# A change to a kernel

A Trainium2 kernel in raw Bass. Each change is traced through the code before it is run; then its result is given, and at the end why.

## The inputs

From the reference program:

~~~python
kernel_name = 'mk_gnn_ffn_d2_gnn_r16_f87fe8'
~~~

The reference program's inputs, by name, type and shape:

~~~text
x: float32 [3125, 256]
src: int32 [50000]
dst: int32 [50000]
edge_attr_64: float32 [50000, 64]
L0_gnn_W_message: float32 [320, 256]
L0_gnn_mlp_W0: float32 [256, 256]
L0_gnn_mlp_b0: float32 [256]
L0_gnn_mlp_W1: float32 [256, 256]
L0_gnn_mlp_b1: float32 [256]
L0_gnn_mlp_W2: float32 [256, 256]
L0_gnn_mlp_b2: float32 [256]
L0_gnn_ln_aggr_scale: float32 [256]
L0_gnn_ln_aggr_bias: float32 [256]
L0_gnn_ln_out_scale: float32 [256]
L0_gnn_ln_out_bias: float32 [256]
L0_ffn_gate_w: float32 [256, 16]
L0_ffn_gate_b: float32 [16]
L0_ffn_w1: float32 [16, 256, 512]
L0_ffn_b1: float32 [16, 512]
L0_ffn_w2: float32 [16, 512, 256]
L0_ffn_b2: float32 [16, 256]
L0_ffn_gamma: float32 [256]
L0_ffn_beta: float32 [256]
L1_gnn_W_self: float32 [256, 256]
L1_gnn_W_neigh: float32 [256, 256]
L1_ffn_router_w: float32 [8, 256]
L1_ffn_w1: float32 [8, 256, 256]
L1_ffn_b1: float32 [8, 256]
L1_ffn_w2: float32 [8, 256, 256]
L1_ffn_b2: float32 [8, 256]
~~~

## The kernel

This version passes the check below. Parts that the changes do not touch are left out, as marked.

~~~python
from contextlib import ExitStack
from itertools import groupby
import numpy as np
import concourse.bass as bass
from concourse import mybir
P = 128
F32 = mybir.dt.float32
BF16 = mybir.dt.bfloat16
I32 = mybir.dt.int32
U32 = mybir.dt.uint32
ALU = mybir.AluOpType
ACT = mybir.ActivationFunctionType
AX_X = mybir.AxisListType.X
ds = bass.ds
TU = 5
GC = 4
GU = 2
HR = 4
HOTS = 3
ER = 5
BLOCKS = 4
# ... lines 22 to 27 stand in the diff
WINDOW = 80
MORE_GROUPS = (10, 8)
MORE_LOW = (336, 580)
MORE_W = 304
MORE_SPAN = 13
def build(nc, a, out):
    N, D = a["x"].shape
    E_N, DE = a["edge_attr_64"].shape
    T = -(-N // P)
    NPAD = T * P
    LAST = N - (T - 1) * P
    IT = T // TU
    assert IT * TU == T and D == 256
    GE = GC * P
    NG = -(-E_N // GE)
    GI = NG // GU
    assert GI * GU == NG and NG <= P
    E_LAST = E_N - (NG - 1) * GE
    P_LAST = E_LAST // GC
    assert P_LAST * GC == E_LAST
# ... lines 48 to 54 stand in the diff
    MW = T * MORE_SPAN
    TG = DENSE_GROUPS + sum(MORE_GROUPS)
    NS1 = NG - TG
    assert IT > 2 and 2 * AW <= 512 and DW <= 512 and GC * TG <= 512 and TG <= P
    assert MW <= 512 and MORE_W <= 512 and MORE_SPAN >= SPAN
    def groups_above(node):
        return NG * (1.0 - (max(node, 0) / N) ** 0.5)
    class Plan:
        def __init__(self, sequence, groups_by, starts, nodes, lowest=0):
            self.sequence, self.groups_by, self.starts, self.nodes, self.lowest = sequence, groups_by, starts, nodes, lowest
            self.sum_steps = len(groups_by) - 1
            self.gathered = [o for o, g in enumerate(sequence) if g >= DENSE_GROUPS]
            assert len(sequence) == groups_by[-1] == len(set(sequence))
            self.needs = [min(self.groups_before(u), self.covering(t)) for t, u in zip(nodes, starts)]
        def covering(self, t):
            last = NG - int(groups_above(t * P - WINDOW) + 2)
            if t <= DENSE_TILES or t < self.lowest or last not in self.sequence:
                return len(self.sequence)
            return 1 + max(o for o, g in enumerate(self.sequence) if g >= last)
        def groups_of(self, u):
            return range(self.groups_by[u], self.groups_by[u + 1]) if u < self.sum_steps else range(0)
        def groups_before(self, u):
            return self.groups_by[min(u, self.sum_steps)]
# ... lines 78 to 94 stand in the diff
        nodes = [1, 0] + list(range(T - 1, 11, -1)) + [3, 11, 2, 10, 9, 5, 4, 8, 7, 6]
        assert sorted(nodes) == list(range(T))
        needs = [min(NS1, int(groups_above(t * P - WINDOW) + 2)) if t >= MORE_TILE else 0 for t in nodes]
        steps = nodes.index(8)
        by = [0]
        for u in range(1, steps + 1):
            by.append(min(NS1, max(by[-1] + 1, needs[u], round(NS1 * u / steps))))
        return Plan(list(range(NG - 1, TG - 1, -1)), by, list(range(T)), nodes, MORE_TILE)
    MORE_TILE = (MORE_LOW[-1] + MORE_W - 1) // P
    plan1 = late_plan()
    STEPS1 = plan1.sum_steps
    assert plan0.sum_steps == STEPS0 and plan1.groups_by[-1] == NS1
    assert all(p.groups_of(u) for p in (plan0, plan1) for u in range(p.sum_steps))
    def base_limit(g):
        if g < DENSE_GROUPS:
            return min(plan0.base_limit(n) for n in range(DENSE_GROUPS))
# ... lines 111 to 123 stand in the diff
            second = min(max(n - FIRST_PASS_BY, 0), PASSES_BY - FIRST_PASS_BY) / (PASSES_BY - FIRST_PASS_BY)
            return round(PIECES // 2 * first) + round(PIECES // 2 * second)
        return range(by(u), by(u + 1))
    CHUNKS = len(MORE_GROUPS)
    LATE_UNITS = [sum(MORE_GROUPS[:c]) * GC for c in range(CHUNKS + 1)]
    UNITS_BY = (0, 6, 11)
    PIECES_BY = ((6, 14), (14, 19))
    def spread(items, first, end, u):
        def by(n):
            return round(len(items) * min(max(n - first, 0), end - first) / (end - first))
        return items[by(u):by(u + 1)]
    def late_units_of(u):
        return [v for c in range(CHUNKS) for v in spread(range(LATE_UNITS[c], LATE_UNITS[c + 1]), UNITS_BY[c], UNITS_BY[c + 1], u)]
    def late_pieces_of(u):
        return [i for c in range(CHUNKS) for i in spread(range(c * K2 * IT, (c + 1) * K2 * IT), *PIECES_BY[c], u)]
    def parts(of_step, q):
        return of_step[q:q + 1] if q < 3 else of_step[3:]
    def late_join_at(u, q):
        last = parts(late_pieces_of(u), q - 1) if q else parts(late_pieces_of(u - 1), 3)
        return [i // IT for i in last if i % IT == IT - 1]
    def joins_before(u):
        return sum(len(late_join_at(w, q)) for w in range(u) for q in range(4))
    def chunks_for(tile):
        return max([c + 1 for c in range(CHUNKS) if MORE_LOW[c] < (tile + 1) * P and tile * P < MORE_LOW[c] + MORE_W], default=0)
    assert all(joins_before(u) >= K2 * chunks_for(t) for t, u in zip(plan1.nodes, plan1.starts))
    assert all(t >= MORE_TILE or MORE_LOW[-1] + MORE_W <= (MORE_TILE + 1) * P for t in plan1.nodes)
    assert max(MORE_LOW) + MORE_W <= NPAD and UNITS_BY[1] <= PIECES_BY[0][0] and UNITS_BY[2] <= PIECES_BY[1][0]
    def passes_before(u):
        return 2 if u >= PASSES_BY else 1 if u >= FIRST_PASS_BY else 0
    E0, _, F0 = a["L0_ffn_w1"].shape
    E1, _, F1 = a["L1_ffn_w1"].shape
    def n_blocks(experts):
        most = 2 * N // P + experts
        return most
    NB0, NB1 = -(-n_blocks(E0) // BLOCKS) * BLOCKS, -(-n_blocks(E1) // BLOCKS_LATE) * BLOCKS_LATE
    XS_ROWS = NB0 * P
    NO_ROW = 2 * NPAD
    n_dram = nc.dram_tensor("n_rows", [NPAD, D], F32, kind="Internal").ap()
    token_dram = nc.dram_tensor("token_rows", [NPAD, D], F32, kind="Internal").ap()
    hs_dram = nc.dram_tensor("sparse_rows", [NPAD, D], F32, kind="Internal").ap()
    ys_dram = nc.dram_tensor("expert_out", [XS_ROWS, D], F32, kind="Internal").ap()
    placed_dram = nc.dram_tensor("placed_rows", [2 * NPAD, D], F32, kind="Internal").ap()
    with ExitStack() as ctx:
# ... lines 167 to 171 left out
        def sem(name):
            step_sems.append(nc.alloc_semaphore(name=name))
# ... lines 174 to 189 left out
        before = sb("before", [P, P])
# ... lines 191 to 235 left out
        adj = sb("adj", [P, T, DW + SPAN], F32, c_adj)
        with ExitStack() as c1:
# ... lines 238 to 253 left out
            span_col, room_col, low_col, wide_col, off_col = (sb(f"dense_{n}", [P, 1], F32, c1) for n in ("span", "room", "low", "wide", "off"))
# ... lines 255 to 286 left out
            assert 0 < G_MAIN < NG - 1 and 0 < X_MAIN < LAST
            block = c1.enter_context(nc.Block())
            @block.sync
            def _(sp):
# ... lines 291 to 294 left out
                    load_x(p, TU)
                load_x(IT - 1, TU - 1)
                sp.wait_ge(s_pad, 1)
                sp.dma_start(X[0:X_MAIN, T - 1, :], a["x"][(T - 1) * P:(T - 1) * P + X_MAIN, :]).then_inc(x_in[IT - 1], 16)
                sp.dma_start(X[X_MAIN:LAST, T - 1, :], a["x"][(T - 1) * P + X_MAIN:N, :]).then_inc(x_in[IT - 1], 16)
                small = [(b1r0[:], a["L0_ffn_b1"].rearrange("e (j p) -> (e j) p", p=P)),
                         (b1r1[:], a["L1_ffn_b1"].rearrange("e (j p) -> (e j) p", p=P)),
                         (router_rows[:], a["L1_ffn_router_w"]),
                         (bmr[3 * K2:4 * K2, :], a["L0_gnn_ln_aggr_scale"].rearrange("(k p) -> k p", p=P)),
                         (bmr[4 * K2:5 * K2, :], a["L0_gnn_ln_aggr_bias"].rearrange("(k p) -> k p", p=P))]
                for l in range(3):
                    small.append((bmr[K2 * l:K2 * l + K2, :], a[f"L0_gnn_mlp_b{l}"].rearrange("(k p) -> k p", p=P)))
                for to, src in small:
                    sp.dma_start(to, src).then_inc(s_rows, 16)
                assert len(small) == N_ROWS
                for p in range(IT):
                    sp.wait_ge(s_na, p + 1)
                    if p == IT - 1:
                        sp.wait_ge(s_nm, 1)
                    t = p * TU
                    sp.dma_start(n_dram[t * P:(t + TU) * P, :].rearrange("(t p) d -> p t d", p=P), NR[:, t:t + TU, :]).then_inc(s_n, 16)
                sp.wait_ge(s_n, 16 * IT)
            @block.gpsimd
            def _(pool):
                nc.gpsimd.memset(srci[:], 0)
                nc.gpsimd.memset(dsti[:], -1)
                nc.gpsimd.memset(X[:, T - 1, :], 0.0).then_inc(s_pad, 1)
                nc.gpsimd.memset(eps5[:], 1e-5)
                nc.gpsimd.memset(eps6[:], 1e-6)
                nc.gpsimd.memset(ident[:], 0.0)
                nc.gpsimd.memset(ones[:], 1.0)
                nc.gpsimd.memset(before[:], 1.0)
                nc.gpsimd.iota(iota_i[:], [[1, P]], base=0, channel_multiplier=0)
                nc.gpsimd.iota(offi[:], [[P, T]], base=0, channel_multiplier=0)
                nc.gpsimd.iota(iterations_left[:], [[-1, IT]], base=IT - 1, channel_multiplier=0)
                nc.gpsimd.iota(rowid[:], [[P, T]], base=0, channel_multiplier=1)
                at = 0
                for most, same in groupby(base_limit(g) for g in range(NG)):
                    n = len(list(same))
                    nc.gpsimd.memset(limit[0:1, at:at + n], float(most))
                    at += n
# ... lines 336 to 343 stand in the diff
                nc.gpsimd.iota(iota_ai[:], [[1, MW]], base=0, channel_multiplier=0)
                nc.gpsimd.memset(rel_tab[:], -1.0).then_inc(s_pc, 1)
                pool.wait_ge(s_pc, 1)
                nc.gpsimd.affine_select(out=ident[:], in_=ident[:], compare_op=ALU.not_equal, fill=1.0,
                                        base=0, pattern=[[-1, P]], channel_multiplier=1)
                nc.gpsimd.affine_select(out=before[:], in_=before[:], compare_op=ALU.is_gt, fill=0.0,
                                        base=0, pattern=[[1, P]], channel_multiplier=-1)
                for k in range(len(kinds) - 1, 0, -1):
                    if k < len(kinds) - 1:
                        pool.wait_ge(s_pc, len(kinds) - k)
                    for j, col in enumerate(cols):
                        if kinds[k - 1][j + 1] != kinds[k][j + 1]:
                            last = nc.gpsimd.affine_select(out=col[:], in_=col[:], compare_op=ALU.is_ge, fill=float(kinds[k - 1][j + 1]),
                                                           base=-kinds[k][0], pattern=[[0, 1]], channel_multiplier=1)
                    if k > 1:
                        last.then_inc(s_pc, 1)
                nc.gpsimd.tensor_copy(iota_w[:], iota_i[:])
                nc.gpsimd.tensor_copy(win_off[:], offi[:])
                nc.gpsimd.tensor_scalar(row_1[:], rowid[:], 1.0, None, ALU.add)
                for k in range(2):
                    nc.gpsimd.tensor_scalar(place_1[:, :, k], rowid[:], 2.0, float(k + 1), ALU.mult, ALU.add)
                nc.gpsimd.tensor_scalar(row_far[:], rowid[:], float(N), FAR, ALU.is_ge, ALU.mult).then_inc(s_cst, 1)
                nc.gpsimd.tensor_copy(iota_at[:], iota_ai[:])
                for h in range(3):
                    for w in range(0, WIN, WIN // 4):
                        nc.gpsimd.memset(sumT[:, h, w:w + WIN // 4], 0.0)
                dense_dst = dstf[0:TG, :].rearrange("g (c e) -> g c e", c=GC)
                pool.wait_ge(s_pt, 1)
                nc.gpsimd.tensor_copy(low_f[:], low_i[:])
                nc.gpsimd.tensor_copy(at_f[:], high_i[:]).then_inc(s_pt, 1)
                pool.wait_ge(s_pt, 2)
                nc.gpsimd.tensor_scalar(at_f[:], at_f[:], span_col[0:TG, 0:1], None, ALU.mult).then_inc(s_pt, 1)
                pool.wait_ge(s_dn, 1)
                nc.gpsimd.tensor_tensor(rel_f[:], dense_dst, tile_min[:].unsqueeze(2).to_broadcast([TG, GC, P]), ALU.subtract).then_inc(s_pt, 1)
                pool.wait_ge(s_pt, 4)
                nc.gpsimd.tensor_tensor(at_f[:], at_f[:], rel_f[:].rearrange("g c e -> g (c e)"), ALU.add).then_inc(s_tab, 1)
            @block.scalar
            def _(act):
                act.wait_ge(s_pad, 1)
                for tab, name in ((srci, "src"), (dsti, "dst")):
# ... lines 384 to 627 left out
        class Sums:
            def __init__(self, tag, c, rows_dram, with_edges, GR, plan):
                self.rows_dram, self.with_edges, self.halves, self.plan = rows_dram, with_edges, 3 if with_edges else 2, plan
                self.GR, self.groups, self.gathers = GR, len(plan.sequence), len(plan.gathered)
# ... lines 632 to 644 left out
            def load_edges(self, sp, o):
                g, s = self.plan.sequence[o], o % ER
# ... lines 647 to 653 left out
            def gather(self, pool, n):
                g, s = self.plan.sequence[self.plan.gathered[n]], n % self.GR
# ... lines 656 to 661 left out
            def products(self, pe, o):
                h, e = o % HR, o % ER
                n = self.plan.gathered.index(o) if o in self.plan.gathered else None
                r = n % self.GR if n is not None else None
                pe.wait_ge(self.hot_ready, o + 1)
                if self.with_edges:
                    pe.wait_ge(self.edges_in[e], (o // ER + 1) * 16)
                if n is not None:
                    pe.wait_ge(self.gathered[r], (n // self.GR + 1) * 16 * GC)
                if o >= 2:
                    pe.wait_ge(self.added, o - 1)
                if n is not None:
                    for half in range(self.halves):
                        for k in range(GC):
                            rows = self.EA[:, e, k, :] if half == 2 else self.G[:, r, k, half * P:(half + 1) * P]
                            last = nc.tensor.matmul(self.ps[o % 2][0:rows.shape[1], half * P:half * P + WINDOW], rows, self.OH[:, h, k, 0:WINDOW],
                                                    start=(k == 0), stop=(k == GC - 1))
                else:
                    for k in range(GC):
                        last = nc.tensor.matmul(self.ps[o % 2][0:DE + 1, 0:NARROW], self.EA[:, e, k, :], self.OH[:, h, k, 0:NARROW],
                                                start=(k == 0), stop=(k == GC - 1))
                last.then_inc(self.summed, 1)
            def hot(self, dve, o):
                if o >= self.groups:
# ... lines 686 to 689 left out
                nc.vector.tensor_tensor(
                    self.OH[:, o % HR, :, 0:w], iota_w[:, 0:w].unsqueeze(1).to_broadcast([P, GC, w]),
                    rel_tab[:, self.plan.sequence[o], :].unsqueeze(2).to_broadcast([P, GC, w]),
                    ALU.is_equal).then_inc(self.hot_ready, 1)
            def hot_and_add(self, dve, o):
                self.hot(dve, o + 2)
                if o >= 1:
                    self.add(dve, o - 1)
            def add(self, dve, o):
                g = self.plan.sequence[o]
                base = dve.value_load(base_row[0:1, g:g + 1], min_val=0, max_val=NPAD)
                dve.wait_ge(self.summed, o + 1)
                if o >= 1:
                    dve.wait_ge(self.added, o)
                if o in self.plan.gathered:
                    window = sumT[:, 0:self.halves, ds(base, WINDOW)]
                    sums = self.ps[o % 2][:, 0:self.halves * P].rearrange("p (h w) -> p h w", h=self.halves)[:, :, 0:WINDOW]
                else:
                    window, sums = sumT[0:DE + 1, 2, ds(base, NARROW)], self.ps[o % 2][0:DE + 1, 0:NARROW]
                nc.vector.tensor_tensor(window, window, sums, ALU.add).then_inc(self.added, 1)
        class Adjacency:
# ... lines 711 to 715 left out
            def clear(self, act):
                for t in range(0, T, TU):
                    last = nc.scalar.activation(adj[:, t:t + TU, :], ones[:, 0:1].unsqueeze(2).to_broadcast([P, TU, DW + SPAN]), ACT.Copy, scale=0.0)
                last.then_inc(self.cleared, 1)
            def tiles_of(self, v):
                return DENSE_GROUPS - 1 - v // 2, v % 2 * 2
            def squares(self, act, v):
                if v >= UNITS:
# ... lines 724 to 731 left out
            def hot(self, act, v):
                if v >= UNITS:
# ... lines 734 to 737 left out
            def count(self, pe, v):
                pe.wait_ge(self.hot_ready, v + 1)
                if v >= 1:
                    pe.wait_ge(self.added, 2 * v)
                for j in range(2):
                    last = nc.tensor.matmul(self.ps[:, j * 256:j * 256 + AW], self.hot_rows[:, v % HOTS, j, 0:P], self.hot_rows[:, v % HOTS, j, P:P + AW],
                                            start=True, stop=True)
                last.then_inc(self.counted, 1)
            def add(self, dve, v):
                g, k = self.tiles_of(v)
                bases = [dve.value_load(adj_base[0:1, g, k + j:k + j + 1], min_val=0, max_val=DW) for j in range(2)]
                dve.wait_ge(self.counted, v + 1)
                if v == 0:
                    dve.wait_ge(self.cleared, 1)
                for j in range(2):
                    if 2 * v + j > 0:
                        dve.wait_ge(self.added, 2 * v + j)
                    window = adj[:, :, ds(bases[j], SPAN)]
                    nc.vector.tensor_tensor(window, window, self.ps[:, j * 256:j * 256 + AW].rearrange("p (t w) -> p t w", t=T),
                                            ALU.add).then_inc(self.added, 1)
            def columns(self, second):
                return (0, P) if second else (P, DW - P)
            def piece(self, pe, q):
                half_pass = PIECES // 2
                second, half, first = q // half_pass, q % half_pass // IT, q % IT * TU
                if q == 0:
                    pe.wait_ge(self.added, 2 * UNITS)
# ... lines 765 to 772 left out
            def join(self, dve, q, sums_added, groups):
# ... lines 774 to 778 left out
                dve.wait_ge(sums_added, groups)
                window = sumT[:, 0:K2, base:base + n]
                nc.vector.tensor_tensor(window, window, self.ps[:, 0:K2 * n].rearrange("p (h w) -> p h w", h=K2), ALU.add).then_inc(self.joined, 1)
        class LateAdjacency:
            def __init__(self, tag, c):
                self.adj = sb(tag + "adj_more", [P, CHUNKS, T, MORE_W + MORE_SPAN], F32, c)
# ... lines 785 to 793 left out
            def clear(self, act):
                for c in range(CHUNKS):
                    for t in range(0, T, TU):
                        last = nc.scalar.activation(self.adj[:, c, t:t + TU, :], ones[:, 0:1].unsqueeze(2).to_broadcast([P, TU, MORE_W + MORE_SPAN]), ACT.Copy, scale=0.0)
                    last.then_inc(self.cleared, 1)
            def tile_of_unit(self, v):
                return DENSE_GROUPS + v // GC, v % GC
# ... lines 801 to 813 left out
            def count(self, pe, v):
                pe.wait_ge(self.hot_ready, v + 1)
                if v >= 2:
                    pe.wait_ge(self.added, v - 1)
                nc.tensor.matmul(self.ps[v % 2][:, 0:MW], self.hot_rows[:, v % HOTS, 0:P], self.hot_rows[:, v % HOTS, P:P + MW],
                                 start=True, stop=True).then_inc(self.counted, 1)
            def add(self, dve, v):
                g, k = self.tile_of_unit(v)
                base = dve.value_load(adj_base[0:1, g, k:k + 1], min_val=0, max_val=MORE_W)
                dve.wait_ge(self.counted, v + 1)
                if v in LATE_UNITS:
                    dve.wait_ge(self.cleared, LATE_UNITS.index(v) + 1)
                if v > 0:
                    dve.wait_ge(self.added, v)
                window = self.adj[:, self.chunk_of(v), :, ds(base, MORE_SPAN)]
                nc.vector.tensor_tensor(window, window, self.ps[v % 2][:, 0:MW].rearrange("p (t w) -> p t w", t=T), ALU.add).then_inc(self.added, 1)
            def piece(self, pe, i):
# ... lines 831 to 839 left out
                for t in range(first, first + TU):
                    last = nc.tensor.matmul(self.ps_part[:, 0:MORE_W], NR[:, t, half * P:(half + 1) * P], self.adj[:, c, t, 0:MORE_W],
# ... lines 842 to 844 left out
            def join(self, dve, n, sums_added, groups):
                c, half = n // K2, n % K2
                dve.wait_ge(self.passed, n + 1)
                if groups > 0:
                    dve.wait_ge(sums_added, groups)
                if n > 0:
                    dve.wait_ge(self.joined, n)
                window = sumT[:, half, MORE_LOW[c]:MORE_LOW[c] + MORE_W]
                nc.vector.tensor_tensor(window, window, self.ps_part[:, 0:MORE_W], ALU.add).then_inc(self.joined, 1)
        class AnyOrder:
            def __init__(self, tag, c, sums):
                self.sums = sums
# ... lines 857 to 862 left out
                (self.idx_ready, self.hot_ready, self.summed, self.added, self.ones_set, self.done) = (
                    sem(tag + "any_" + n) for n in ("idx_ready", "hot_ready", "summed", "added", "ones_set", "done"))
# ... lines 865 to 879 left out
            def sync(self, sp):
                if not self.sums.with_edges:
                    return
                EA = self.sums.EA
# ... lines 884 to 906 left out
            def pool(self, pool):
                G, rows_dram, idx = self.sums.G, self.sums.rows_dram, self.idx
# ... lines 909 to 924 left out
            def act(self, act):
# ... lines 926 to 938 left out
                act.wait_ge(self.done, 1)
            def products(self, s):
                G, EA, OH = self.sums.G, self.sums.EA, self.sums.OH_any
                for h in range(self.sums.halves):
                    for k in range(GC):
                        rows = EA[:, s, k, :] if h == 2 else G[:, s, k, h * P:(h + 1) * P]
                        last = nc.tensor.matmul(self.sums.ps[s][0:rows.shape[1], h * P:(h + 1) * P], rows, OH[:, s, k, :],
                                                start=(k == 0), stop=(k == GC - 1))
                return last
            def pe(self, pe):
                if self.sums.with_edges:
                    pe.wait_ge(self.ones_set, 1)
                def body(i, first):
                    for s in range(GU):
                        pe.wait_ge(self.hot_ready, i * GU + s + 1)
                        if self.sums.with_edges:
# ... lines 955 to 958 left out
                        self.products(s).then_inc(self.summed, 1)
                self.in_loops(pe, body)
                def wide(g):
                    if self.sums.with_edges:
                        pe.wait_ge(self.w_edge, (g + 1) * 16)
                    hold(pe, "pe", self.w_gath, (g + 1) * 16 * GC)
                def window(g, w, n):
                    pe.wait_ge(self.w_hot, n)
                    self.products(0).then_inc(self.w_sum, 1)
                self.wide_groups(pe, wide, window)
                pe.wait_ge(self.done, 1)
            def dve(self, dve):
                OH, halves = self.sums.OH_any, self.sums.halves
# ... lines 972 to 976 left out
                def add(base, s):
                    window = sumT[:, 0:halves, ds(base, P)]
                    return nc.vector.tensor_tensor(window, window,
                                                   self.sums.ps[s][:, 0:halves * P].rearrange("p (h w) -> p h w", h=halves), ALU.add)
# ... lines 981 to 991 left out
                if self.sums.with_edges:
                    nc.vector.memset(self.sums.EA[:, 0:GU, :, DE:DE + 1], 1.0).then_inc(self.ones_set, 1)
# ... lines 994 to 1005 left out
                    base = dve.value_load(self.wbase[0:1, 0:1], min_val=0, max_val=NPAD)
                    dve.wait_ge(self.w_sum, n)
                    add(base, 0).then_inc(self.w_turn, 1)
                dve.wait_ge(self.added, NG)
                dve.wait_ge(self.hot_ready, NG + 1)
                dve.sem_inc(self.w_turn, 1)
                self.wide_groups(dve, wide, window, lambda: dve.wait_ge(self.w_turn, NG * (T - 1) + 1))
                dve.sem_inc(self.done, 1)
        def load_weights(act, last_bias):
            loads = [(w_edges[0:DE, 0:D], a["L0_gnn_W_message"][D:D + DE, :]),
                     (w_nodes[:], a["L0_gnn_W_message"][0:D, :].rearrange("(k p) n -> p k n", p=P))]
            for l in range(3):
                loads.append((w_mlp[:, l, :, :], a[f"L0_gnn_mlp_W{l}"].rearrange("(k p) n -> p k n", p=P)))
            for k, name in enumerate(LN_NAMES):
                loads.append((ln_rows[:, k, :], a[name].rearrange("(a n) -> a n", a=1).to_broadcast([P, D])))
            loads += [(gate_w0[:], a["L0_ffn_gate_w"].rearrange("(k p) n -> p k n", p=P)),
                      (gate_b0[:], a["L0_ffn_gate_b"].rearrange("(a n) -> a n", a=1).to_broadcast([P, E0])),
                      (last_bias, a["L0_gnn_mlp_b2"].rearrange("(a n) -> a n", a=1).to_broadcast([P, D]))]
            assert len(loads) == N_LOADS
            for to, src in loads:
                act.dma_start(to, src).then_inc(s_w, 16)
        def sums_and_nodes(tag, rows_dram, with_edges, Stage, plan, GR):
            with ExitStack() as c:
                sums, stage = Sums(tag, c, rows_dram, with_edges, GR, plan), Stage(tag, c)
                any_order = AnyOrder(tag, c, sums)
                adjacency = Adjacency(tag, c) if with_edges else None
                more = None if with_edges else LateAdjacency(tag, c)
                step_of, groups_of = plan.step_of, plan.groups_of
                block = c.enter_context(nc.Block())
                at_step = {step_of(n) + lag: {} for n in range(T) for lag in range(LAGS + 1)}
                for n in range(T):
                    for lag in range(LAGS + 1):
                        at_step[step_of(n) + lag][lag] = n
                STEPS = step_of(T - 1) + LAGS + 1
                def tile_at(u):
                    def at(lag, with_round=False):
                        n = at_step.get(u, {}).get(lag)
                        if n is None:
                            return None
                        t = Turn(n, plan.nodes[n])
                        return (t, n % TU, n // TU) if with_round else (t, n % TU)
                    return at
# ... lines 1048 to 1056 stand in the diff
                                more.count(pe, v)
                            for i in parts(late_pieces_of(u), q):
                                more.piece(pe, i)
                        for o in parts(groups_of(u), q):
                            sums.products(pe, o)
                    return group
                def groups_added(u, q):
                    if u >= plan.sum_steps:
                        return sums.groups
                    return max(plan.groups_by[u] + min(q + 1, len(groups_of(u))) - 1, 0)
                def joined_by(u, q):
                    return joins_before(u) + sum(len(late_join_at(u, w)) for w in range(q))
                def adds_at(u, dve):
                    def group(q):
                        if more and parts(groups_of(u), q) and joined_by(u, q):
                            dve.wait_ge(more.joined, joined_by(u, q))
                        for o in parts(groups_of(u), q):
                            sums.hot_and_add(dve, o)
# ... lines 1075 to 1083 stand in the diff
                                more.add(dve, v)
                            for n in late_join_at(u, q):
                                more.join(dve, n, sums.added, groups_added(u, q))
                    return group
                @block.sync
                def _(sp):
                    if more:
                        more.load_rows(sp, rows_dram)
                    with when(sp, mixed_flag):
                        stage.n_stores.begin(sp)
                        any_order.sync(sp)
                        tile_steps_back(sp, lambda at: stage.store_rows(sp, at), 5)
                        stage.n_stores.wait_all(sp)
                    with when(sp, order_flag):
                        stage.n_stores.begin(sp)
                        if with_edges:
                            sp.wait_ge(sums.ones_set, 1)
                        for u in range(STEPS + 2):
                            if with_edges:
                                for o in groups_of(u):
                                    sums.load_edges(sp, o)
                            if u >= 2:
                                stage.store_rows(sp, tile_at(u - 2))
                        stage.n_stores.wait_all(sp)
                @block.gpsimd
                def _(pool):
                    with when(pool, mixed_flag):
                        any_order.pool(pool)
                    with when(pool, order_flag):
                        for o in range(sums.gathers):
                            sums.gather(pool, o)
                @block.scalar
                def _(act):
                    (adjacency or more).clear(act)
                    if with_edges:
                        load_weights(act, stage.last_bias[:])
                    with when(act, mixed_flag):
                        any_order.act(act)
                        tile_steps_back(act, lambda at: stage.act(act, at, nothing), 5)
                    with when(act, order_flag):
                        if adjacency:
                            for v in range(HOTS - 1):
                                adjacency.squares(act, v)
                                adjacency.hot(act, v)
                        if more:
                            for v in range(HOTS - 1):
                                more.hot(act, v)
                        def hots_at(u):
# ... lines 1132 to 1138 stand in the diff
                        for u in range(STEPS):
                            def sums_in(u=u):
                                n = plan.starts.index(u)
                                node = plan.nodes[n]
                                if plan.needs[n] and node >= plan.lowest:
                                    act.wait_ge(sums.added, plan.needs[n])
                                if adjacency and passes_before(u):
                                    act.wait_ge(adjacency.joined, passes_before(u))
                                if more and chunks_for(node):
                                    act.wait_ge(more.joined, K2 * chunks_for(node))
                            stage.act(act, tile_at(u), sums_in, hots_at(u))
                @block.tensor
                def _(pe):
                    with when(pe, mixed_flag):
                        any_order.pe(pe)
                        if with_edges:
                            pe.wait_ge(s_w, 16 * N_LOADS)
                            pe.wait_ge(stage.S["skip_in"], 1)
                        tile_steps_back(pe, lambda at: stage.pe(pe, at, nothing), 5)
                    with when(pe, order_flag):
                        if with_edges:
                            pe.wait_ge(sums.ones_set, 1)
                        for u in range(STEPS):
                            if with_edges and u == AHEAD:
                                pe.wait_ge(s_w, 16 * N_LOADS)
                                pe.wait_ge(stage.S["skip_in"], 1)
                            stage.pe(pe, tile_at(u), products_at(u, pe))
                @block.vector
                def _(dve):
                    if with_edges:
                        sums.clear(dve)
                    with when(dve, mixed_flag):
                        any_order.dve(dve)
                        if with_edges:
                            dve.wait_ge(s_w, 16 * N_LOADS)
                            stage.add_skip_to_matrix(dve)
                        tile_steps_back(dve, lambda at: stage.dve(dve, at, nothing), 5)
                        stage.finish(dve)
                    with when(dve, order_flag):
                        if with_edges:
                            nc.vector.memset(sums.EA[:, 0, :, 0:DE], 0.0)
                            nc.vector.memset(sums.EA[:, :, :, DE:DE + 1], 1.0).then_inc(sums.ones_set, 1)
                        sums.hot(dve, 0)
                        sums.hot(dve, 1)
                        for u in range(STEPS):
                            if with_edges and u == AHEAD:
# ... lines 1185 to 1190 left out
        class NodeMlp:
# ... lines 1192 to 1211 left out
            def act(self, act, at, sums_in, group=nothing):
                S, yT = self.S, self.yT
                def relu(l, ps_l, t, done):
# ... lines 1215 to 1220 left out
                    last.then_inc(done, 1)
# ... lines 1222 to 1234 left out
                    wait_tile(act, S["first"], x[0])
# ... lines 1236 to 1253 left out
            def pe(self, pe, at, group):
                S, hT = self.S, self.hT
                def layer(l, ps_l, s, done):
# ... lines 1257 to 1260 left out
                    last.then_inc(done, 1)
# ... lines 1262 to 1307 left out
            def dve(self, dve, at, group):
# ... lines 1309 to 1311 left out
                def add_skip(t, s, ready, done):
                    wait_tile(dve, ready, t)
                    nc.vector.tensor_tensor(hT[:, s, :, :], hT[:, s, :, :], self.yT[:], ALU.add).then_inc(done, 1)
# ... lines 1315 to 1397 left out
        def route(tag, E, NB, logits=None, beside=None, ahead=None):
            with ExitStack() as c:
# ... lines 1400 to 1418 left out
                def in_sums(*sizes, dt=F32):
                    names, first = "abcd"[:len(sizes)], taken[0]
                    taken[0] += int(np.prod(sizes)) // (2 if dt == BF16 else 1)
                    assert taken[0] <= 3 * WIN
                    rows = free_rows[:, first:taken[0]]
                    rows = rows.bitcast(BF16) if dt == BF16 else rows
                    return rows.rearrange(f"p ({' '.join(names)}) -> p {' '.join(names)}", **dict(zip(names, sizes)))
# ... lines 1426 to 1624 left out
        def experts(tag, E, F, NB, w1, b1_cols, w2, b2, func, on_chip=None, ahead=None, shift=None, ending=None):
# ... lines 1626 to 1628 left out
            with ExitStack() as c:
# ... lines 1630 to 1649 left out
                assert NI * BU == NB
# ... lines 1651 to 1772 left out
                def _(act):
                    def index(b, s):
                        act.wait_ge(turned, b + 1 - BU)
                        nc.scalar.activation(idx[:, s:s + 1], token[:, ds(b, 1)], ACT.Copy).then_inc(idx_ready, 1)
# ... lines 1777 to 1790 left out
                    def body(i, first, final=False):
                        for s in range(BU):
# ... lines 1793 to 1795 left out
                            if not (final or on_chip):
                                index(b + BU, s)
# ... lines 1798 to 1865 left out
            def add(self, eng, on, t, s, r, out):
                wait_tile(eng, self.scaled, t)
                eng.wait_ge(self.own_in[s], (r + 1) * 16)
                on.tensor_tensor(out, self.Y[:, s, 0, :], self.own[:, s, :], ALU.add).then_inc(self.once, 1)
                wait_tile(eng, self.once, t)
                on.tensor_tensor(out, self.Y[:, s, 1, :], out, ALU.add).then_inc(self.twice, 1)
        def sparse_products():
            STRUCK = -2.0 ** 127
            with ExitStack() as c:
# ... lines 1875 to 1921 left out
                def _(act):
# ... lines 1923 to 1953 left out
                    for h in range(K2):
                        nc.scalar.activation(sumT[:, h, 0:DW], ps_sum[h][:, 0:DW], ACT.Copy)
                @block.tensor
                def _(pe):
                    pe.wait_ge(S["w_in"], 32)
                    def step(at):
# ... lines 1960 to 1969 left out
                        if x := at(6):
                            t, s = x
                            wait_tile(pe, S["sparse"], t)
                            for h in range(K2):
                                last = nc.tensor.matmul(ps_sum[h][:, 0:DW], WK[:, s, h * P:(h + 1) * P], tile_of(adj, t)[:, 0:DW],
# ... lines 1975 to 2128 left out
            def add(self, dve):
                for n in range(T + 1):
                    if n < T:
                        dve.wait_ge(self.rows_in[n // TU][0], 16)
                        nc.vector.scalar_tensor_tensor(X[:, n, :], self.Y[0][:, n, :], top_w[:, n, 0:1], X[:, n, :], ALU.mult, ALU.add).then_inc(self.once, 1)
                    if n >= 1:
                        t = n - 1
                        dve.wait_ge(self.once, t + 1)
                        dve.wait_ge(self.rows_in[t // TU][1], 16)
                        nc.vector.scalar_tensor_tensor(X[:, t, :], self.Y[1][:, t, :], top_w[:, t, 1:2], X[:, t, :], ALU.mult, ALU.add).then_inc(self.ready, 1)
# ... lines 2139 to 2147 left out
        sums_and_nodes("O0", n_dram, True, NodeMlp, plan0, 5)
# ... lines 2149 to 2187 left out
~~~

## The check

Each version is built for the chip and then run in the instruction-level simulator with its race detector on. The run must end, and the outputs must be finite and agree with the reference within bounds. A version can fail by a data race, a semaphore race, a deadlock, NaN or inf, wrong values, a read of memory that it has not written, or a refusal by the build. The simulator fills memory that was never written with NaN and refuses most reads of bytes that still belong to an earlier tile. The race detector takes semaphore waits and drains, with what follows from them, as order. Queue order serves between TensorE's matmuls and transposes, except in the row-tile case below; on another engine it does not order a compute instruction's write after an earlier compute instruction's read, whatever the distance. It also counts as data races, when nothing orders them, two engines on one PSUM bank and 32-partition quadrant, reads included; two matmuls from different row tiles of one tiling mode into one bank and quadrant; and two Pool instructions in which different Q7 cores both read or both write the same 16 partitions, the cores being counted from each operand's start partition. A wait on an engine's compute instruction covers its earlier compute instructions. Most reads of SBUF or PSUM bytes last written under another tensor's name are refused, padding included.

## Change 1, to the kernel above

~~~diff
--- before.py
+++ after.py
@@ -22,6 +22,7 @@
 BLOCKS_LATE = 8
 FAR = 1.0e6
 DENSE_GROUPS = 33
+CLEAR_GROUP = 36
 DENSE_TILES = 3
 SPAN = 8
 NARROW = 32
@@ -48,7 +49,7 @@
     WIN = NPAD + P
     K2 = D // P
     LAGS = 5
-    AHEAD = 2
+    AHEAD = 1
     NS = NG - DENSE_GROUPS
     DW = DENSE_TILES * P
     AW = T * SPAN
@@ -78,17 +79,26 @@
         def step_of(self, n):
             return self.starts[n]
         def base_limit(self, g):
-            done = [t for t, needed in zip(self.nodes, self.needs) if t >= self.lowest and needed <= self.sequence.index(g)]
+            done = [t for t, needed in zip(self.nodes, self.needs) if t >= max(self.lowest, DENSE_TILES) and needed <= self.sequence.index(g)]
             return min(done) * P - WINDOW if done else NPAD
-    GATHER_STEPS = 22
+    GATHER_STEPS = 24
+    FIRST_GATHERS = 4
+    UPPER_FIRST = 18
+    DENSE_AT = UPPER_FIRST + AHEAD
     def early_plan():
-        far, near = list(range(NG - 1, DENSE_GROUPS - 1, -1)), list(range(DENSE_GROUPS - 1, -1, -1))
+        nodes = list(range(T - 1, T - 1 - UPPER_FIRST, -1)) + list(range(DENSE_TILES - 1, -1, -1)) + list(range(T - 1 - UPPER_FIRST, DENSE_TILES - 1, -1))
+        far, near, border = (list(range(n - 1, low - 1, -1)) for n, low in ((NG, CLEAR_GROUP), (DENSE_GROUPS, 0), (CLEAR_GROUP, DENSE_GROUPS)))
+        def far_by(u):
+            return min(u, 1) * FIRST_GATHERS + (NG - DENSE_GROUPS - FIRST_GATHERS) * max(u - 1, 0) // (GATHER_STEPS - 1)
+        far[far_by(DENSE_AT) - len(border):far_by(DENSE_AT) - len(border)] = border
         sequence, by = [], [0]
         for u in range(GATHER_STEPS):
-            of_far, of_near = (groups[len(groups) * u // GATHER_STEPS:len(groups) * (u + 1) // GATHER_STEPS] for groups in (far, near))
+            of_far = far[far_by(u):far_by(u + 1)]
+            of_near = near[len(near) * min(u, DENSE_AT) // DENSE_AT:len(near) * min(u + 1, DENSE_AT) // DENSE_AT]
             sequence += of_far[:1] + of_near[:1] + of_far[1:] + of_near[1:]
             by.append(len(sequence))
-        return Plan(sequence, by, [n + AHEAD for n in range(T)], [T - 1 - n for n in range(T)])
+        assert min(sequence[by[DENSE_AT]:]) >= CLEAR_GROUP
+        return Plan(sequence, by, [n + AHEAD for n in range(T)], nodes)
     plan0 = early_plan()
     STEPS0 = GATHER_STEPS
     def late_plan():
@@ -111,13 +121,17 @@
         return min(plan0.base_limit(g), plan1.base_limit(g)) if g >= TG else plan0.base_limit(g)
     UNITS = 2 * DENSE_GROUPS
     PIECES = 4 * IT
-    UNIT_STEPS = 17
-    FIRST_PASS_BY, PASSES_BY = plan0.step_of(T - DENSE_TILES), plan0.step_of(T - 1)
+    UNIT_STEPS, RAMP, RAMP_UNITS = 16, 5, 22
+    FIRST_PASS_BY, PASSES_BY = (plan0.step_of(plan0.nodes.index(t)) for t in (DENSE_TILES - 1, 0))
     assert UNIT_STEPS < FIRST_PASS_BY < PASSES_BY and base_limit(0) >= DW and DENSE_TILES * P == DW
     def units_of(u):
         def by(n):
-            return round(UNITS * min(n, UNIT_STEPS) / UNIT_STEPS)
+            if n <= RAMP:
+                return RAMP_UNITS * n // RAMP
+            return RAMP_UNITS + round((UNITS - RAMP_UNITS) * (min(n, UNIT_STEPS) - RAMP) / (UNIT_STEPS - RAMP))
         return range(by(u), by(u + 1))
+    def quarter(of_step, q):
+        return of_step[len(of_step) * q // 4:len(of_step) * (q + 1) // 4]
     def pieces_of(u):
         def by(n):
             first = min(max(n - UNIT_STEPS, 0), FIRST_PASS_BY - UNIT_STEPS) / (FIRST_PASS_BY - UNIT_STEPS)
@@ -336,8 +350,10 @@
                 nc.gpsimd.memset(ends[:], -1.0)
                 kinds = [(0, SPAN, DW - SPAN, -FAR, NARROW, 0)]
                 for c in range(CHUNKS):
-                    kinds.append((DENSE_GROUPS + sum(MORE_GROUPS[:c]), MORE_SPAN, MORE_LOW[c] + MORE_W - MORE_SPAN,
-                                  MORE_LOW[c] - 1 + MORE_SPAN, P + 1, -MORE_LOW[c]))
+                    first = DENSE_GROUPS + sum(MORE_GROUPS[:c])
+                    for g, low in ((first, MORE_LOW[c]), (CLEAR_GROUP, DW)):
+                        if g == first or first < g < first + MORE_GROUPS[c]:
+                            kinds.append((g, MORE_SPAN, MORE_LOW[c] + MORE_W - MORE_SPAN, low - 1 + MORE_SPAN, P + 1, -MORE_LOW[c]))
                 cols = (span_col, room_col, low_col, wide_col, off_col)
                 for col, value in zip(cols, kinds[-1][1:]):
                     nc.gpsimd.memset(col[:], float(value))
@@ -1048,9 +1064,9 @@
                 def products_at(u, pe):
                     def group(q):
                         if adjacency:
-                            for v in parts(units_of(u), q):
+                            for v in quarter(units_of(u), q):
                                 adjacency.count(pe, v)
-                            for i in parts(pieces_of(u), q):
+                            for i in quarter(pieces_of(u), q):
                                 adjacency.piece(pe, i)
                         else:
                             for v in parts(late_units_of(u), q):
@@ -1075,9 +1091,9 @@
                         if u == plan.sum_steps and q == 0:
                             sums.add(dve, sums.groups - 1)
                         if adjacency:
-                            for v in parts(units_of(u), q):
+                            for v in quarter(units_of(u), q):
                                 adjacency.add(dve, v)
-                            for i in parts(pieces_of(u), q):
+                            for i in quarter(pieces_of(u), q):
                                 adjacency.join(dve, i, sums.added, groups_added(u, q))
                         else:
                             for v in parts(late_units_of(u), q):
@@ -1132,7 +1148,7 @@
                             def group(q):
                                 for v in parts(late_units_of(u), q) if more else ():
                                     more.hot(act, v + HOTS - 1)
-                                for v in parts(units_of(u), q) if adjacency else ():
+                                for v in quarter(units_of(u), q) if adjacency else ():
                                     adjacency.squares(act, v + HOTS - 1)
                                     adjacency.hot(act, v + HOTS - 1)
                             return group
~~~

### Trace

1. The diff, in order:
- `CLEAR_GROUP = 36`, a new constant.
- `AHEAD` 2 to 1: plan0 starts, and the `u == AHEAD` waits on `s_w` and `skip_in`.
- `base_limit` ignores tiles below `DENSE_TILES`: the `limit` row.
- `early_plan`: node order, group sequence with a "border", 24 steps.
- `UNIT_STEPS, RAMP, RAMP_UNITS`, the pass steps, `units_of`, and a new `quarter`.
- `kinds`: one more entry, so the five `dense_*` columns and `s_pc`.
- `products_at`, `adds_at`, `hots_at`: `quarter` replaces `parts` for units and pieces, touching adjacency PSUM and `sumT`.

2. T first. Late-plan node 3 sits at index 2+(T-12) and needs chunk 0 joined, whose pieces end at step 14. T=20 gives 10, which the passing assert would refuse; T=25 gives 15. Tile 5 then starts at 20 and tile 4 at 21, past 19. T=25 fits, so N lies in 3073..3200, IT=5, PIECES=20.
New nodes: 24..7 (18 of them), then 2,1,0, then 6,5,4,3: 25 distinct entries. Starts are n+1.

3. NG follows from the print: `NG = -(-E_N // GE)` with 50000 edges and GE = 512 gives 98. `groups_above` puts group g near N(g/NG)². The windows 336..640 for groups 33..42 and 580..884 for 43..50 need N/NG² between about 0.314 and 0.340. With N at most 3200 and NG even, 98 suits best (E near 50000); 100 fits at the edge with N near 3200. Both are tried below.

4. The sequence with NG=98. `far` is 97..36 (62 entries), border is 35,34,33, and `far_by(u)=4+61(u-1)//23`. `far_by(18)=49`, `far_by(19)=51`, `far_by(24)=65`. The border goes in at 48, so groups 35,34,33 are at 48..50, all before `DENSE_AT=19`. `near` reaches 33 at u=19. Thus `sequence[by[19]:]` holds only groups of 36 and up, and the assert holds. Length 65+33=98 matches NG without duplicates, and every step has groups (step 0: 4 far, 1 near).

5. Can a tile be read before its sums are complete? `needs` is min(`groups_before(u)`, `covering(t)`). Tile 24 at u=1 gets `by[1]=5`, and the next far group is held by a limit of 24*128-80=2992, well above its expected base. Tile 7 at u=18 has groups down to the point before the border; the next is about 50, expected near 813 for N=3125 against 7*128-80=816. Is that too tight? Its covering is NG-int(groups_above(816)+2): 98*(1-0.511)=47.9, so last = 98-49 = 49, whose group comes later still; `needs` is `by[18]`. Before u=18, far[0:49] is 97..50 without border (48 entries) plus group 35. So 50 is already in, and group 49 (base near 781) is the first under the 816 limit. The margin is about 35 nodes; exceeding it should only send the run down the `mixed_flag` path, whose selection is in left-out lines.

6. Tiles 2,1,0 start at u=19,20,21 and now have no `base_limit`. What keeps later windows off columns below 384? `(CLEAR_GROUP, DW)` adds the kind (36, 13, 627, 396, 129, -336) between 33 and 43. Later groups are 36 and up, expected from about 422. The use of `low_col` is left out; the printed value follows the passing formula with 384 for the low. For c=1, `43 < 36` is false, so there are four kinds.

7. The column build. k=3: no extra wait, the last select increments `s_pc` to 2. k=2: waits len-k=2, changes only `low_col`, increments to 3. k=1: waits 3 and rewrites the columns. `last` is always newly set (at k=2 it is the low column). The waits order each rewrite of a column after the former, and `span_col` is read after later `s_pt` increments. No count is short.

8. Units: `by` is 0,4,8,13,17,22, then four per step to 66 at 16. Five units split by `quarter` as 1,1,1,2, four as 1,1,1,1. PE, DVE and ACT use the same split. ACT makes hot v+2 at unit v; in the two-unit quarter, v=a+1 was made at unit a-1 one quarter before. `count(v)` needs `added >= 2v`, from the DVE's earlier unit. No cycle. `piece(0)` in step 16, q=1, waits for 132, reached at the end of step 15.

9. Passes: FIRST_PASS_BY=19, PASSES_BY=21. Pieces by n are 0,3,7,10 for 16..19, then 15,20. Piece 9 falls in step 18, q=3; piece 19 in step 20, q=3. Formerly both came after step 22, where `groups_added` gave all groups. Now its count matters: does `by[u] + min(q + 1, len(groups_of(u))) - 1` cover each add already issued? `parts` puts every group from index 3 into q=3, so a step of five would issue by+4 adds while the wait asks by+3.
For NG=98, step 18 holds far[49:51]=34,33 and two near, length 4: 34, 1, 33, 0. At q=3, o=by+3 issues `add(by+2)`, which is group 33. Added is by+3, exactly the join's wait. The join on columns 128..383 is ordered after group 33.

10. The add after the join is group 0: `sumT[0:DE + 1, 2, ...]`, while the join writes halves 0:K2. No overlap. Later gathered windows start at 384 or above by step 6. For piece 19, step 20 has far_by 54..57, three groups; q=3 adds none, issued by+2, wait by+2. Covered.

11. For NG=100, step 18 would hold 35, near, 34, 33, near: five groups. Then `add` of group 33 (window near 348..427) is issued just before a join that waits one short, a same-engine overlap. The Trainium skill's Vector page says its drain does not make such a read-after-write safe. This case needs NG=100, which the printed `edge_attr_64` of 50000 rows does not give.

12. Reads and deadlock: tile 2 at u=19 waits `by[19]` adds and one join (DVE step 18); tile 0 at u=21 waits two joins (step 20). PE's piece 9 precedes its q=3 products, so `passed` does not depend on the join. `base_limit(0)` is at least 816, over 384, so the assert holds. With `AHEAD=1`, PE step 0 needs hots, edges, gathers and the `added` counts of earlier units and groups, and DVE reaches step 1 without `skip_in`. `needs[0]=5` is met by `add(4)` at step 1, q=0. Four first gathers fit GR=5.

13. Weighed: the riskiest access is the first `join` beside border group 33. For NG=98, `dve.wait_ge(sums_added, groups)` covers it exactly; for NG=100 it would race. Everything else closes on printed lines, apart from the hidden meaning of `low_col`. The forecast is a pass.

Verdict before the run: it passes the check (chance of passing: 68 in 100).

### Result

The version deadlocked.

~~~text
DeadlockException: Deadlock detected!
simulate(): machine quiescent with 21 timeline(s) still parked — deadlock:
  core 0 I-1220: parked on SemWait { wait: SyncWait { sync_type: semaphore, id: 115, ant_name: Some("O0summed"), wait_mode: sem_ge_imm, wait_value: Some(13), wait_reg: None }, receive_overhead_ns: 8 }
  core 0 I-2509: parked on SemWait { wait: SyncWait { sync_type: semaphore, id: 183, ant_name: Some("O0adj_counted"), wait_mode: sem_ge_imm, wait_value: Some(13), wait_reg: None }, receive_overhead_ns: 8 }
[cut]
~~~

## Trying a fix

`O0summed` at 13 is also what the Vector queue awaits, in `Sums.add` for o=12. `O0adj_counted` at 13 is missing unit 12; its waiter is likely the Scalar queue in a left-out line of `hot` or `squares`. Step 2 has units 8..12, so `quarter` puts 11 and 12 in q=3. With NG=98 its groups are o=9..13, and `parts` puts 12 and 13 there. PE runs `count(11)`, then `count(12)`, which waits for `added` 24, and only then `products(12)`. DVE runs `hot_and_add(13)` first, whose `add(12)` needs `products(12)`; `adjacency.add(11)`, which would reach 24, comes after. The five-unit ramp steps under `quarter` set this off, in step 4 wherever q=3 has two groups as well. A repair can give DVE the order of PE, units before groups. Doing so in `adds_at` keeps the ramp and covers every quarter.

~~~diff
--- before.py
+++ after.py
@@ -1087,4 +1087,7 @@
                         if more and parts(groups_of(u), q) and joined_by(u, q):
                             dve.wait_ge(more.joined, joined_by(u, q))
+                        if adjacency:
+                            for v in quarter(units_of(u), q):
+                                adjacency.add(dve, v)
                         for o in parts(groups_of(u), q):
                             sums.hot_and_add(dve, o)
@@ -1092,6 +1095,4 @@
                             sums.add(dve, sums.groups - 1)
                         if adjacency:
-                            for v in quarter(units_of(u), q):
-                                adjacency.add(dve, v)
                             for i in quarter(pieces_of(u), q):
                                 adjacency.join(dve, i, sums.added, groups_added(u, q))
~~~

`adjacency.add(11)` now needs only `count(11)`, so `count(12)` and then `products(12)` can proceed. The hot rows of a quarter's units are made in earlier quarters, so the earlier wait on `counted` closes no new cycle. No count or buffer changes, and joins still follow the group adds. The remaining risk is a fault that the deadlock hid: the join beside border group 33 if a step holds five groups, or the unprinted stage waits with `AHEAD = 1`. A pass is likelier. Chance of passing: 79 in 100.

The patched version passed the check.

The pass confirms that running the unit adds before the group adds in `adds_at` removes the cycle; the patched version was not run on a chip. It cures the fault and keeps the ramp, adding no semaphore. It gives up the group adds of a quarter going ahead of its unit adds on DVE. Naming ACT as the waiter on `counted` was a guess at left-out lines. Putting products before counts in `products_at` is another place, untested.

## Why change 1 failed

The deciding rule comes from the code: two in-order queues close a cycle when the only increment that each one awaits stands behind the other's wait. In the passing kernel `units_of` never gave more than four units a step, so `parts` gave q=3 at most one of them. `Adjacency.count` then waited only for a unit add of an earlier quarter. A chip would likely hang too (not run), since its in-order queues honour the same semaphores.

The trace in hindsight. Step 8 failed. It found the split "1,1,1,2" and closed with "`count(v)` needs `added >= 2v`, from the DVE's earlier unit. No cycle." It ran the units alone, without the groups of the same quarter, so it missed what stood in front of that earlier unit's add. Merging both lists for step 2 would have shown it.

Step 9 had noticed that q=3 takes all groups from index 3, but used this only for the joins. Step 12 checked deadlock for step 0, step 1 and the passes, missing the ramp. Step 13's "Everything else closes on printed lines" therefore did not hold.

Step 11's conditional race at NG=100 is not settled by the message, which fits both sizes. The patched version keeps the same `groups_added` arithmetic and passed, so that case likely does not arise at the tested shape.

To carry over. When a change alters how two lists of work are interleaved on two in-order queues, as where one quarter comes to hold two units as well as two groups, write out both engines' merged issue order and check each wait against what stands before its increment on the other engine.
